# A change to a kernel

A Trainium2 kernel in Tile for eight cores. Each change is traced through the code before it is run; then its result is given, and at the end why.

## The inputs

From the reference program:

~~~python
kernel_name = 'mk_metaformer_d1_conv_nchw768_r4_2f63f2'
_drawn_inputs = setup_float32
def setup_float32(seed: int=0):
    np.random.seed(seed)
    _w = jnp.asarray
    def _rec_inputs():
        import jax
        import jax.numpy as jnp
        _gk = jax.random.key(0)
        x = -0.0002221 + 1 * jax.random.normal(jax.random.fold_in(_gk, 1), (8, 192, 16, 16), jnp.float32)
        return x
    x = _rec_inputs()
    def _L0_conv_setup():
        import jax, jax.numpy as jnp
        import numpy as np
        K = 7
        PAD = K // 2
        EPS = 1e-12
        def _offsets():
            offs = []
            offs += [(i, i) for i in range(K)]
            offs += [(i, K // 2) for i in range(K)]
            offs += [(i, K - 1 - i) for i in range(K)]
            offs += [(K // 2, i) for i in range(K)]
            return offs
        key = jax.random.key(0)
        k1, k2, k3 = jax.random.split(key, 3)
        B, C, H, W = (8, 192, 16, 16)
        OUT_C = 192
        feature = jax.random.normal(k1, (B, C, H, W), dtype=jnp.float32)
        conv_w = jax.random.normal(k2, (OUT_C, C + 4 * K), dtype=jnp.float32) * 0.02
        conv_b = jax.random.normal(k3, (OUT_C,), dtype=jnp.float32) * 0.02
        return {'feature': feature, 'conv_w': conv_w, 'conv_b': conv_b}
    _L0_conv_all = _L0_conv_setup()
    _L0_conv_in = {k: v for k, v in _L0_conv_all.items() if k in ('conv_w', 'conv_b')}
    del _L0_conv_all
    def _L0_ffn_setup():
        import jax, jax.numpy as jnp
        import numpy as np
        E = 8
        TOP_K = 2
        CAP_RATIO = 1.2
        key = jax.random.key(0)
        k1, k2, k3, k4 = jax.random.split(key, 4)
        B, L, D, H = (2, 512, 192, 512)
        x = jax.random.normal(k1, (B, L, D), dtype=jnp.float32)
        Wg = jax.random.normal(k2, (D, E), dtype=jnp.float32) * 0.02
        W1 = jax.random.normal(k3, (E, D, 2 * H), dtype=jnp.float32) * 0.02
        W2 = jax.random.normal(k4, (E, H, D), dtype=jnp.float32) * 0.02
        return {'x': x, 'Wg': Wg, 'W1': W1, 'W2': W2}
    _L0_ffn_all = _L0_ffn_setup()
    _L0_ffn_in = {k: v for k, v in _L0_ffn_all.items() if k in ('Wg', 'W1', 'W2')}
    del _L0_ffn_all
    return {'x': x, 'L0_conv_conv_w': _L0_conv_in['conv_w'], 'L0_conv_conv_b': _L0_conv_in['conv_b'], 'L0_ffn_Wg': _L0_ffn_in['Wg'], 'L0_ffn_W1': _L0_ffn_in['W1'], 'L0_ffn_W2': _L0_ffn_in['W2']}
def setup_float32(seed=0):
    import zlib
    import numpy as np
    out = dict(_drawn_inputs(seed))
    spreads = {}
    factors = {'L0_conv_conv_b': 2.894, 'L0_ffn_Wg': 5.361, 'L0_ffn_W1': 4.639, 'L0_ffn_W2': 4.642}
    for name, (base, spread) in spreads.items():
        noise = np.random.default_rng([zlib.crc32(name.encode()), seed]).standard_normal(out[name].shape)
        drawn = base * np.exp(spread * noise) if base else spread * noise
        out[name] = jnp.asarray(drawn.astype(out[name].dtype))
    for name, factor in factors.items():
        out[name] = (out[name] * factor).astype(out[name].dtype)
    return out
def setup_inputs():
    return {k: jnp.asarray(v).astype(jnp.bfloat16) for k, v in setup_float32(0).items()}
~~~

## The kernel

This version passes the check below.

~~~python
import numpy as np
import concourse.bass as bass
from concourse import mybir
from concourse.libnrt import PhysicalAddress, get_dma_mask_from_physical, logical_to_physical_core_id
F32 = mybir.dt.float32
BF16 = mybir.dt.bfloat16
U32 = mybir.dt.uint32
ALU = mybir.AluOpType
ACTF = mybir.ActivationFunctionType
POOL = mybir.EngineType.Pool
SP = mybir.EngineType.SP
ORDERED = {mybir.EngineType.PE, mybir.EngineType.DVE, mybir.EngineType.Activation, POOL}
B, C, HW = 8, 192, 256
E, H = 8, 512
CAP = 307
PAD = 52
S = 96
ND = 2
GROUPS = [list(range(8))]
def input_shard_spec():
    return {"x": (("core_a", "core_b", "hbm"), None, None, None)}
def offsets():
    K = 7
    o = [(i, i) for i in range(K)] + [(i, 3) for i in range(K)]
    o += [(i, K - 1 - i) for i in range(K)] + [(3, i) for i in range(K)]
    return [(r - 3, c - 3) for r, c in o]
def valid_table():
    t = np.zeros((128, 2, 28), np.float32)
    for blk in range(2):
        for p in range(128):
            h, w = divmod(blk * 128 + p, 16)
            for k, (dr, dc) in enumerate(offsets()):
                t[p, blk, k] = 0 <= h + dr < 16 and 0 <= w + dc < 16
    return t.reshape(128, 56)
def kernel(tc, ins, outs):
    nc = tc.nc
    x, out = ins["x"], outs[0]
    cw_d, cb_d = ins["L0_conv_conv_w"], ins["L0_conv_conv_b"]
    wg_d, w1_d, w2_d = ins["L0_ffn_Wg"], ins["L0_ffn_W1"], ins["L0_ffn_W2"]
    vt_d = nc.inline_tensor(valid_table(), name="valid_tab")
    with (
        tc.sbuf_pool(name="c", bufs=1) as cp,
        tc.sbuf_pool(name="wk", bufs=3) as wk,
        tc.psum_pool(name="ps", bufs=1) as ps,
        tc.manual_schedule(engines=ORDERED),
    ):
        def bank(i, shape, dtype, name):
            return ps.tile(shape, dtype, name=name, tag=f"b{i}")
        xc = cp.tile([96, 2, 256], BF16, name="xc")
        nc.sync.dma_start(xc[:], x[0].rearrange("(j p) h w -> p j (h w)", p=96))
        cw = cp.tile([96, 2, 220], BF16, name="cw")
        nc.scalar.dma_start(cw[:], cw_d.rearrange("(j p) c -> p j c", p=96))
        wcT = cp.tile([29, 192], BF16, name="wcT")
        nc.sync.dma_start(wcT[28:29, :], cb_d.rearrange("(a c) -> a c", a=1))
        vt = cp.tile([128, 2, 28], F32, name="vt")
        nc.sync.dma_start(vt[:], vt_d[:, :].rearrange("p (b k) -> p b k", b=2))
        w1, w2 = [], []
        def load_expert(e):
            a = cp.tile([128, 3, 512], BF16, name=f"w1_{e}")
            for hlf in range(2):
                nc.sync.dma_start(a[64 * hlf:64 * hlf + 64],
                                  w1_d[e, :, 512 * hlf:512 * hlf + 512].rearrange("(j p) f -> p j f", p=64))
            b = cp.tile([128, 4, 192], BF16, name=f"w2_{e}")
            nc.sync.dma_start(b[:], w2_d[e].rearrange("(p b) d -> p b d", b=4))
            w1.append(a)
            w2.append(b)
        wg = cp.tile([128, 2, 8], BF16, name="wg")
        load_expert(0)
        for e in range(1, E):
            load_expert(e)
            if e == 1:
                nc.sync.dma_start(wg[:, 0, :], wg_d[0:128, :])
                nc.sync.dma_start(wg[0:64, 1, :], wg_d[128:192, :])
        spin = cp.tile([1, 1], F32, name="spin")
        nc.vector.memset(spin[:], 0.0)
        nc.scalar.activation(spin[:], spin[:], ACTF.Silu)
        shift = cp.tile([128, 384], BF16, name="shift")
        nc.vector.memset(shift[:], 1.0)
        nc.gpsimd.affine_select(shift[:], shift[:], [[-1, 384]], ALU.is_equal, 0.0, base=128, channel_multiplier=1)
        ident = shift[:, 128:256]
        prods = cp.tile([96, 13, 2, PAD + 256], BF16, name="prods")
        nc.vector.memset(prods[:, :, :, 0:PAD], 0.0)
        neg1 = cp.tile([96, 96], BF16, name="neg1")
        nc.vector.memset(neg1[:], -1.0)
        cen = cp.tile([96, 96], BF16, name="cen")
        nc.vector.tensor_scalar(cen[:], ident[:96, :96], 192.0, -1.0, op0=ALU.mult, op1=ALU.add)
        ones = cp.tile([128, 256], BF16, name="ones")
        nc.vector.memset(ones[:], 1.0)
        mh = cp.tile([128, 4], F32, name="mh")
        nc.vector.memset(mh[:], -0.5)
        corrT = [cp.tile([29, 128], BF16, name=f"corrT{b}") for b in range(2)]
        for b in range(2):
            nc.vector.memset(corrT[b][:], 1.0)
        nc.gpsimd.memset(prods[:, :, :, PAD + 204:PAD + 256], 0.0)
        lo = cp.tile([128, 2, 256], BF16, name="lo")
        nc.gpsimd.memset(lo[:, :, 192:256], 0.0)
        iota8 = cp.tile([128, 8], F32, name="iota8")
        nc.gpsimd.iota(iota8[:], [[1, 8]], base=0, channel_multiplier=0, allow_small_or_imprecise_dtypes=True)
        def spin_pe(n, i):
            idle = bank(i, [128, 256], F32, "idle")
            for _ in range(n):
                nc.tensor.matmul(idle[:], ones[:, 0:128], ones[:], start=True, stop=True)
        cps = [bank(i, [96, 256], F32, f"cps{i}") for i in range(2)]
        for j in range(2):
            for i in range(2):
                nc.tensor.matmul(cps[j][:], (cen if i == j else neg1)[:], xc[:, i, :], start=(i == 0), stop=(i == 1))
        cc_ = cp.tile([96, 2, 256], BF16, name="cc_")
        nc.scalar.mul(cc_[:, 0, :], cps[0][:], 1.0 / 192)
        nc.vector.tensor_scalar(cc_[:, 1, :], cps[1][:], 1.0 / 192, None, op0=ALU.mult)
        for j in range(2):
            nc.scalar.activation(prods[:, 12, j, PAD:PAD + 256], cps[j][:], ACTF.Square, scale=1.0 / 192)
        WT = cp.tile([96, 2, 192], BF16, name="WT")
        wps = bank(3, [96, 2, 192], BF16, "wps")
        for oj in range(2):
            for j in range(2):
                nc.tensor.transpose(wps[:, j, 96 * oj:96 * oj + 96], cw[:, oj, 96 * j:96 * j + 96], ident[:96, :96])
        nc.scalar.copy(WT[:], wps[:])
        wcps = bank(4, [28, 192], BF16, "wcps")
        for oj in range(2):
            nc.tensor.transpose(wcps[:, 96 * oj:96 * oj + 96], cw[:, oj, 192:220], ident[:96, :96])
        X = [bank(i, [128, 192], F32, f"X{i}") for i in (2, 6)]
        for blk in range(2):
            for j in range(2):
                nc.tensor.matmul(X[blk][:, 96 * j:96 * j + 96], xc[:, j, 128 * blk:128 * blk + 128], ident[:96, :96],
                                 start=(j == 0), stop=True, skip_group_check=True)
        R0 = bank(5, [128, 4], F32, "R0")
        def window(k, n0, j):
            return prods[:, k, j, PAD + n0:PAD + n0 + 128]
        for blk in range(2):
            for j in range(2):
                nc.tensor.matmul(R0[:, 2 + blk:3 + blk], xc[:, j, 128 * blk:128 * blk + 128], ones[:96, 0:1],
                                 start=(j == 0), stop=(j == 1))
        for blk in range(2):
            for j in range(2):
                nc.tensor.matmul(R0[:, blk:blk + 1], window(12, 128 * blk, j), ones[:96, 0:1],
                                 start=(j == 0), stop=(j == 1))
        offs = offsets()
        flat = [dr * 16 + dc for dr, dc in offs]
        half = [(o, s) for o, s in enumerate(flat) if s > 0]
        index = {dd: o for o, dd in enumerate(offs)}
        pooled = [2, 5]
        def product(k):
            o, s = half[k]
            eng = nc.gpsimd if k in pooled else nc.vector
            eng.tensor_tensor(prods[:, k, :, PAD:PAD + 256 - s], cc_[:, :, 0:256 - s], cc_[:, :, s:256], ALU.mult)
        corr = [bank(1, [128, 28], F32, "corr0"), bank(5, [128, 28], F32, "corr1")]
        def product_sums(k, blk):
            o, s = half[k]
            neg = index[(-offs[o][0], -offs[o][1])]
            for col, n0 in ((o, 128 * blk), (neg, 128 * blk - s)):
                for j in range(2):
                    nc.tensor.matmul(corr[blk][:, col:col + 1], window(k, n0, j), ones[:96, 0:1],
                                     start=(j == 0), stop=(j == 1))
        def centre_sums(blk):
            for j in range(2):
                nc.tensor.matmul(corr[blk][:, 3:28:7], window(12, 128 * blk, j), ones[:96, 0:4],
                                 start=(j == 0), stop=(j == 1))
        order = [k for k in range(12) if k not in pooled]
        product(pooled[0])
        for k in order[:4]:
            product(k)
        pw = cp.tile([128, 2, 2], F32, name="pw")
        rq = cp.tile([128, 2, 2], F32, name="rq")
        nc.vector.tensor_scalar(pw[:, 0, :], R0[:, 0:2], 1.0 / 192, 1e-6, op0=ALU.mult, op1=ALU.add)
        nc.vector.tensor_copy(pw[:, 1, :], R0[:, 0:2])
        nc.gpsimd.tensor_tensor(rq[:].rearrange("p a b -> p (a b)"), pw[:].rearrange("p a b -> p (a b)"), mh[:],
                                ALU.pow)
        nm = cp.tile([128, 2], F32, name="nm")
        nc.vector.tensor_scalar(nm[:], R0[:, 2:4], -1.0 / 192, None, op0=ALU.mult)
        product(pooled[1])
        for k in order[4:8]:
            product(k)
        r = rq[:, 0, :]
        q = cp.tile([128, 2, 1], F32, name="q")
        qb = cp.tile([128, 2], BF16, name="qb")
        nrm = cp.tile([128, 2], F32, name="nrm")
        qv = cp.tile([128, 2, 28], F32, name="qv")
        nc.vector.scalar_tensor_tensor(q[:, :, 0], r, 1e12, rq[:, 1, :], ALU.mult, ALU.min)
        nc.vector.tensor_tensor(nrm[:], r, nm[:], ALU.mult)
        nc.vector.tensor_copy(qb[:], q[:, :, 0])
        product(order[8])
        nc.vector.tensor_tensor(qv[:], vt[:], q[:].to_broadcast([128, 2, 28]), ALU.mult)
        product(order[9])
        wsp = bank(3, [128, 192], F32, "wsp")
        for j in range(2):
            nc.tensor.matmul(wsp[:], ones[:96, 0:128], WT[:, j, :], start=(j == 0), stop=(j == 1))
        WX = bank(0, [128, 2, 192], F32, "WX")
        for blk in range(2):
            for j in range(2):
                nc.tensor.matmul(WX[:, blk, :], xc[:, j, 128 * blk:128 * blk + 128], WT[:, j, :],
                                 start=(j == 0), stop=(j == 1))
        centre_sums(0)
        for k in order[:5] + pooled[:1]:
            product_sums(k, 0)
        centre_sums(1)
        for k in order[:3]:
            product_sums(k, 1)
        ws = cp.tile([128, 192], F32, name="ws")
        nc.scalar.copy(ws[:], wsp[:])
        nc.scalar.copy(wcT[0:28, :], wcps[:])
        rwx = [cp.tile([128, 192], F32, name=f"rwx{b}") for b in range(2)]
        rws = [cp.tile([128, 192], F32, name=f"rws{b}") for b in range(2)]
        for blk in range(2):
            nc.scalar.mul(rwx[blk][:], WX[:, blk, :], rq[:, 0, blk:blk + 1])
            nc.scalar.mul(rws[blk][:], ws[:], nrm[:, blk:blk + 1])
            nc.gpsimd.tensor_tensor(rwx[blk][:], rwx[blk][:], rws[blk][:], ALU.add)
        for k in order[5:8]:
            product_sums(k, 0)
        qh = cp.tile([128, 2, 28], F32, name="qh")
        def shifted_q(blk, i):
            qs = bank(i, [128, 28], F32, "qs")
            for o, s in enumerate(flat):
                cross = s > 0 if blk == 0 else s < 0
                near = 128 + s
                far = s if blk == 0 else 256 + s
                nc.tensor.matmul(qs[:, o:o + 1], shift[:, near:near + 128], qb[:, blk:blk + 1], start=True,
                                 stop=not cross, skip_group_check=True)
                if cross:
                    nc.tensor.matmul(qs[:, o:o + 1], shift[:, far:far + 128], qb[:, 1 - blk:2 - blk], start=False,
                                     stop=True, skip_group_check=True)
            nc.vector.tensor_tensor(qh[:, blk, :], qs[:], qv[:, blk, :], ALU.mult)
        shifted_q(0, 7)
        for k in order[8:] + pooled[1:]:
            product_sums(k, 0)
        acc = cp.tile([128, 2, 192], F32, name="acc")
        st = cp.tile([128, 2, 6], F32, name="st")
        mv = cp.tile([128, 2, 2], F32, name="mv")
        r2 = [cp.tile([128, 1], F32, name=f"r2{b}") for b in range(2)]
        nmr = cp.tile([128, 2, 1], F32, name="nmr")
        xln = cp.tile([128, 2, 192], F32, name="xln")
        hh = [cp.tile([128, 256], BF16, name=f"hh{b}") for b in range(2)]
        xT = cp.tile([128, 3, 256], BF16, name="xT")
        lT = cp.tile([128, 2, 256], BF16, name="lT")
        corrm = [cp.tile([128, 28], BF16, name=f"corrm{b}") for b in range(2)]
        def corr_scale(blk):
            nc.vector.tensor_tensor(corrm[blk][:], corr[blk][:], qh[:, blk, :], ALU.mult)
        def corr_turn(blk):
            cT = bank(4 - blk, [28, 128], BF16, "cT")
            nc.tensor.transpose(cT[:], corrm[blk][:], ident)
            nc.scalar.copy(corrT[blk][0:28, :], cT[:])
        def corr_conv(blk):
            nc.tensor.matmul(X[blk][:], corrT[blk][:], wcT[:], start=False, stop=True, skip_group_check=True)
        def y_sum(blk):
            nc.vector.tensor_tensor(acc[:, blk, :], X[blk][:], rwx[blk][:], ALU.add)
        def y_stats(blk):
            nc.vector.bn_stats(st[:, blk, :], acc[:, blk, :])
            y_var(blk)
        def y_var(blk):
            nc.vector.bn_aggr(mv[:, blk, :], st[:, blk, :])
            nc.vector.tensor_scalar(r2[blk][:], mv[:, blk, 1:2], 1e-5, None, op0=ALU.add)
            nc.gpsimd.tensor_tensor(r2[blk][:], r2[blk][:], mh[:, 0:1], ALU.pow)
        def normalize(blk):
            for cols, src in ((slice(0, 192), slice(0, 192)), (slice(192, 256), slice(0, 64))):
                nc.vector.tensor_scalar(hh[blk][:, cols], acc[:, blk, src], mv[:, blk, 0:1], r2[blk][:],
                                        op0=ALU.subtract, op1=ALU.mult)
        def to_channels(blk, i):
            xTp = bank(i, [128, 3, 128], BF16, "xTp")
            for j in range(3):
                nc.tensor.transpose(xTp[:, j, :], hh[blk][:, 64 * j:64 * j + 128], ident)
            nc.vector.tensor_copy(xT[:, :, 128 * blk:128 * blk + 128], xTp[:])
        def low_parts(blk):
            nc.vector.scalar_tensor_tensor(nmr[:, blk, :], mv[:, blk, 0:1], -1.0, r2[blk][:], ALU.mult, ALU.mult)
            nc.scalar.activation(xln[:, blk, :], acc[:, blk, :], ACTF.Identity, bias=nmr[:, blk, :],
                                 scale=r2[blk][:])
            nc.gpsimd.tensor_tensor(lo[:, blk, 0:192], xln[:, blk, :], hh[blk][:, 0:192], ALU.subtract)
        def low_to_channels(blk):
            lTp = bank(5 + blk, [128, 2, 128], BF16, "lTp")
            for j in range(2):
                nc.tensor.transpose(lTp[:, j, :], lo[:, blk, 128 * j:128 * j + 128], ident)
            nc.scalar.copy(lT[:, :, 128 * blk:128 * blk + 128], lTp[:])
        nc.gpsimd.memset(wg[64:128, 1, :], 0.0)
        below = cp.tile([8, 8], BF16, name="below")
        nc.gpsimd.memset(below[:], 2.0)
        nc.gpsimd.affine_select(below[:], below[:], [[1, 8]], ALU.is_gt, 0.0, base=0, channel_multiplier=-1)
        tri = cp.tile([128, 128], BF16, name="tri")
        nc.gpsimd.memset(tri[:], 2.0)
        nc.gpsimd.affine_select(tri[:], tri[:], [[1, 128]], ALU.is_ge, 0.0, base=0, channel_multiplier=-1)
        nc.gpsimd.affine_select(tri[:], tri[:], [[1, 128]], ALU.not_equal, 1.0, base=0, channel_multiplier=-1)
        twos = cp.tile([128, 128], BF16, name="twos")
        nc.gpsimd.memset(twos[:], 2.0)
        slots = cp.tile([128, S], BF16, name="slots")
        nc.gpsimd.iota(slots[:], [[2, S]], base=1, channel_multiplier=0, allow_small_or_imprecise_dtypes=True)
        pid = nc.gpsimd.partition_id()
        lower = cp.tile([8, 1, 128], BF16, name="lower")
        nc.gpsimd.tensor_copy(lower[:], below[:, bass.ds(pid, 1)].unsqueeze(2).to_broadcast([8, 1, 128]))
        lgs = cp.tile([128, 2, 8], F32, name="lgs")
        mx = cp.tile([128, 2, 8], F32, name="mx")
        mi = cp.tile([128, 2, 8], U32, name="mi")
        mif = cp.tile([128, 2, 2, 1], F32, name="mif")
        oh = cp.tile([128, 4, 8], BF16, name="oh")
        ohv = oh[:].rearrange("p (b k) e -> p b (k e)", b=2)
        mine = cp.tile([1, 16], BF16, name="mine")
        every = cp.tile([8, 16], BF16, name="every")
        ohw = cp.tile([128, 4, 8], F32, name="ohw")
        wt = cp.tile([128, 2, 8], F32, name="wt")
        def logits():
            lg = bank(7, [128, 2, 8], F32, "lg")
            for blk in range(2):
                cols = slice(128 * blk, 128 * blk + 128)
                for j in range(2):
                    nc.tensor.matmul(lg[:, blk, :], xT[:, 2 * j, cols], wg[:, j, :], start=(j == 0), stop=False)
                for j in range(2):
                    nc.tensor.matmul(lg[:, blk, :], lT[:, j, cols], wg[:, j, :], start=False, stop=(j == 1))
            return lg
        def route(lg):
            nc.vector.tensor_copy(lgs[:], lg[:])
            for blk in range(2):
                nc.vector.max(mx[:, blk, :], lgs[:, blk, :])
            for blk in range(2):
                nc.vector.max_index(mi[:, blk, :], mx[:, blk, :], lgs[:, blk, :])
            nc.vector.tensor_copy(mif[:].rearrange("p b k o -> p b (k o)"), mi[:, :, 0:2])
            nc.vector.tensor_tensor(oh[:], iota8[:].unsqueeze(1).to_broadcast([128, 4, 8]),
                                    mif[:].rearrange("p b k o -> p (b k) o").to_broadcast([128, 4, 8]), ALU.is_equal)
        def counts():
            cntp = bank(7, [1, 16], F32, "cntp")
            for blk in range(2):
                nc.tensor.matmul(cntp[:], ones[:, 0:1], ohv[:, blk, :], start=(blk == 0), stop=(blk == 1))
            nc.scalar.copy(mine[:], cntp[:])
            with tc.collective(replica_groups=GROUPS, shared_outs=[every[:]], sems=1, stream="cnt") as cc:
                (recv,) = cc.sems
                inc = cc.remote_dma_broadcast_einops(every[:], mine[:], remote_sem=recv, repeat="R p f -> S (R p) f")
                cc.wait_inc(recv, inc, acquire=[every[:]])
        def route_weights():
            dd = cp.tile([128, 2, 1], F32, name="dd")
            nc.gpsimd.tensor_tensor(dd[:], mx[:, :, 0:1], mx[:, :, 1:2], ALU.subtract)
            th = cp.tile([128, 2, 1], F32, name="th")
            nc.scalar.activation(th[:], dd[:], ACTF.Tanh, scale=0.5)
            w12 = cp.tile([128, 2, 2, 1], F32, name="w12")
            nc.gpsimd.tensor_scalar(w12[:, :, 0, :], th[:], 0.5, 0.5, op0=ALU.mult, op1=ALU.add)
            nc.gpsimd.tensor_scalar(w12[:, :, 1, :], th[:], -0.5, 0.5, op0=ALU.mult, op1=ALU.add)
            nc.gpsimd.tensor_tensor(ohw[:], oh[:], w12[:].rearrange("p b k o -> p (b k) o").to_broadcast([128, 4, 8]),
                                    ALU.mult)
        rank = cp.tile([128, 2, 16], F32, name="rank")
        ranks = cp.tile([128, 2, 8], F32, name="ranks")
        wtb = cp.tile([128, 2, 8], BF16, name="wtb")
        flag = cp.tile([1, 1], U32, name="flag")
        def rank_tokens():
            rk = bank(7, [128, 2, 16], F32, "rk")
            for blk in range(2):
                nc.tensor.matmul(rk[:, blk, :], tri[:], ohv[:, blk, :], start=True, stop=(blk == 0))
                if blk:
                    nc.tensor.matmul(rk[:, blk, :], twos[:], ohv[:, 0, :], start=False, stop=True)
            nc.vector.tensor_copy(rank[:], rk[:])
            nc.vector.tensor_tensor(ranks[:], rank[:, :, 0:8], rank[:, :, 8:16], ALU.add)
        def overflow_flag():
            n8 = cp.tile([1, 8], F32, name="n8")
            top = cp.tile([1, 8], F32, name="top")
            nc.vector.tensor_tensor(n8[:], mine[:, 0:8], mine[:, 8:16], ALU.add)
            nc.vector.max(top[:], n8[:])
            nc.vector.tensor_copy(flag[:], top[:, 0:1])
        def capacity():
            low = bank(7, [128, 16], F32, "low")
            nc.tensor.matmul(low[:], lower[:, 0, :], every[:], start=True, stop=True)
            pos = cp.tile([128, 2, 16], F32, name="pos")
            nc.vector.tensor_tensor(pos[:], rank[:], low[:].unsqueeze(1).to_broadcast([128, 2, 16]), ALU.add)
            kw = cp.tile([128, 2, 16], F32, name="kw")
            nc.vector.scalar_tensor_tensor(kw[:], pos[:], float(2 * CAP - 1),
                                           ohw[:].rearrange("p (b k) e -> p b (k e)", b=2), ALU.is_le, ALU.mult)
            nc.vector.tensor_tensor(wt[:], kw[:, :, 0:8], kw[:, :, 8:16], ALU.add)
            nc.vector.tensor_copy(wtb[:], wt[:])
        fin = cp.tile([128, 2, 192], BF16, name="fin")
        oT = cp.tile([96, 2, 256], BF16, name="oT")
        land = cp.tile([96, 8, 2, 256], BF16, name="land")
        acts, ups = {}, {}
        def up_mm(e, parts, rhs, n, banks):
            ups[e] = []
            for (h0, h1), (gi, ui) in zip(parts, banks):
                g = bank(gi, [128, h1 - h0, n], F32, "g")
                u = bank(ui, [128, h1 - h0, n], F32, "u")
                ups[e].append((h0, h1, g, u))
                for hb in range(h0, h1):
                    for j in range(3):
                        for hlf, dst in ((1, u), (0, g)):
                            pp = slice(64 * hlf, 64 * hlf + 64)
                            nc.tensor.matmul(dst[:, hb - h0, :], w1[e % E][pp, (j + hlf) % 3, hb:512:4], rhs(pp, j),
                                             start=(j == 0), stop=(j == 2), tile_position=(64 * hlf, 0))
            acts[e] = wk.tile([128, 4, n], BF16, name="act", tag=f"act{n}", bufs=4)
        def silu(e):
            for i, (h0, h1, g, u) in enumerate(ups[e]):
                n = u.shape[2]
                sg = wk.tile([128, h1 - h0, n], BF16, name="sg", tag=f"sg{n}", bufs=4)
                nc.scalar.activation(sg[:], u[:], ACTF.Silu)
                ups[e][i] = (h0, h1, g, sg)
        def mult(e):
            for h0, h1, g, sg in ups.pop(e):
                nc.vector.tensor_tensor(acts[e][:, h0:h1, :], g[:], sg[:], ALU.mult)
        def up_all(d, gi, ui):
            cols = slice(128 * (d // E), 128 * (d // E) + 128)
            up_mm(d, [(0, 4)], lambda pp, j: xT[pp, j, cols], 128, [(gi, ui)])
        def down_all(d, y):
            for hb in range(4):
                nc.tensor.matmul(y, acts[d][:, hb, :], w2[d % E][:, hb, :], start=(hb == 0), stop=(hb == 3))
        pick = [cp.tile([128, 2, S], BF16, name=f"pick{e}") for e in range(E)]
        xg, put, outp = {}, {}, []
        def pick_slots(e):
            for blk in range(2):
                nc.vector.tensor_scalar(pick[e][:, blk, :], slots[:], ranks[:, blk, e:e + 1], None, op0=ALU.is_equal)
        def gather(e):
            xp = bank(2, [128, 3, S], F32, "xp")
            for j in range(3):
                for blk in range(2):
                    nc.tensor.matmul(xp[:, j, :], hh[blk][:, 64 * j:64 * j + 128], pick[e][:, blk, :],
                                     start=(blk == 0), stop=(blk == 1))
            pp = bank(7, [S, 2, 128], BF16, "pp")
            for blk in range(2):
                nc.tensor.transpose(pp[:, blk, :], pick[e][:, blk, :], ident)
            xg[e] = wk.tile([128, 3, S], BF16, name="xg", tag="xg", bufs=3)
            nc.vector.tensor_copy(xg[e][:], xp[:])
            put[e] = wk.tile([S, 2, 128], BF16, name="put", tag="put", bufs=4)
            nc.scalar.copy(put[e][:], pp[:])
        def up(e, parts=1):
            i = e % 2
            if parts == 1:
                up_mm(e, [(0, 4)], lambda pp, j: xg[e][pp, j, :], S, [(i, 3 + i)])
            else:
                up_mm(e, [(0, 2), (2, 4)], lambda pp, j: xg[e][pp, j, :], S, [(i, 3 + i), (1 - i, 4 - i)])
        yps, yss = {}, {}
        def down(e, half=None):
            d0, d1 = (0, 192) if half is None else (96 * half, 96 * half + 96)
            if not half:
                yss[e] = wk.tile([S, 192], BF16, name="ys", tag="ys", bufs=3)
                ws = wk.tile([S, 1], F32, name="ws", tag="ws", bufs=3)
                yps[e] = ws
            y = bank(5, [S, 256], F32, "y")
            if not half:
                for blk in range(2):
                    nc.tensor.matmul(y[:, 200:201], pick[e][:, blk, :], wtb[:, blk, e:e + 1],
                                     start=(blk == 0), stop=(blk == 1))
            for hb in range(4):
                nc.tensor.matmul(y[:, 0:d1 - d0], acts[e][:, hb, :], w2[e][:, hb, d0:d1],
                                 start=(hb == 0), stop=(hb == 3))
            if not half:
                nc.scalar.copy(yps[e][:], y[:, 200:201])
            nc.scalar.mul(yss[e][:, d0:d1], y[:, 0:d1 - d0], yps[e][:])
        def scatter(e, half=None):
            d = slice(0, 192) if half is None else slice(96 * half, 96 * half + 96)
            if not outp:
                outp.append(bank(6, [128, 2, 192], F32, "outp"))
            for blk in range(2):
                nc.tensor.matmul(outp[0][:, blk, d], put[e][:, blk, :], yss[e][:, d],
                                 start=(e == ND and blk == 0), stop=(e == E - 1), skip_group_check=True)
        ov = out.rearrange("b (j p) h w -> p b j (h w)", p=96)
        def finish(j, i):
            d = slice(96 * j, 96 * j + 96)
            nc.vector.tensor_tensor(fin[:, :, d], outp[0][:, :, d], acc[:, :, d], ALU.add)
            oTp = bank(i, [96, 2, 128], BF16, "oTp")
            for blk in range(2):
                nc.tensor.transpose(oTp[:, blk, :], fin[:, blk, d], ident)
            nc.scalar.copy(oT[:, j, :], oTp[:].rearrange("p b n -> p (b n)"))
        def give():
            with tc.collective(replica_groups=GROUPS, shared_outs=[land[:]], sems=2, stream="out") as cc:
                for arm in tc.SwitchCoreId([POOL, SP], n=128):
                    rank_ = arm.logical % 8
                    root = logical_to_physical_core_id(arm.logical - rank_, arm.node_id_4)
                    pa = PhysicalAddress.from_phys(root, node_id=arm.node_id_4)
                    mask = get_dma_mask_from_physical(arm.pa.phys, root)
                    if rank_:
                        for j in range(2):
                            cc.remote_dma(land[:, rank_, j, :], oT[:, j, :], remote_sem=cc.sems[j], pid=pa.pnc,
                                          routing_id=pa.rid, dma_engine_mask=mask)
                    else:
                        cc.wait_entry_barrier(synchronizes=[land[:]])
                        n = sum(get_dma_mask_from_physical(
                            logical_to_physical_core_id(arm.logical + k, arm.node_id_4), root).bit_count()
                            for k in range(1, 8))
                        for j in range(2):
                            nc.sync.dma_start(ov[:, 0, j, :], oT[:, j, :])
                            cc.wait_inc(cc.sems[j], n, acquire=[land[:, :, j, :]])
                            nc.sync.dma_start(ov[:, 1:8, j, :], land[:, 1:8, j, :])
        corr_scale(0)
        for k in order[3:6] + pooled[:1]:
            product_sums(k, 1)
        corr_turn(0)
        shifted_q(1, 3)
        corr_conv(0)
        y_sum(0)
        for k in order[6:] + pooled[1:]:
            product_sums(k, 1)
        corr_scale(1)
        spin_pe(2, 7)
        y_stats(0)
        corr_turn(1)
        spin_pe(2, 7)
        corr_conv(1)
        spin_pe(3, 7)
        normalize(0)
        y_sum(1)
        nc.vector.bn_stats(st[:, 1, :], acc[:, 1, :])
        to_channels(0, 7)
        spin_pe(3, 4)
        y_var(1)
        low_parts(0)
        up_all(0, 0, 3)
        silu(0)
        normalize(1)
        to_channels(1, 7)
        low_to_channels(0)
        up_all(1, 1, 4)
        low_parts(1)
        mult(0)
        silu(1)
        up_all(8, 2, 3)
        mult(1)
        low_to_channels(1)
        silu(8)
        lg = logits()
        up_all(9, 0, 4)
        route(lg)
        mult(8)
        silu(9)
        counts()
        rank_tokens()
        route_weights()
        mult(9)
        pick_slots(2)
        pick_slots(3)
        yd = cp.tile([128, 4, 192], F32, name="yd")
        for i, d in enumerate((0, 1, 8, 9)):
            y = bank(5 + i % 2, [128, 192], F32, "yd")
            down_all(d, y[:])
            nc.scalar.copy(yd[:, i, :], y[:])
        gather(2)
        gather(3)
        pick_slots(4)
        up(2)
        silu(2)
        mult(2)
        gather(4)
        pick_slots(5)
        up(3)
        silu(3)
        overflow_flag()
        capacity()
        mult(3)
        tmp = cp.tile([128, 192], F32, name="tmp")
        for i, d in enumerate((0, 1, 8, 9)):
            nc.gpsimd.tensor_scalar(tmp[:], yd[:, i, :], wt[:, d // E, d % E:d % E + 1], None, op0=ALU.mult)
            nc.gpsimd.tensor_tensor(acc[:, d // E, :], acc[:, d // E, :], tmp[:], ALU.add)
        for e in range(4, E - 1):
            down(e - 2)
            if e + 1 < E:
                gather(e + 1)
            if e > 4:
                scatter(e - 3)
            if e + 2 < E:
                pick_slots(e + 2)
            up(e)
            silu(e)
            mult(e)
        more = nc.values_load(flag[0:1, 0:1], engines=[mybir.EngineType.PE, mybir.EngineType.DVE,
                                                       mybir.EngineType.Activation], min_val=0, max_val=256)
        down(E - 3)
        scatter(E - 4)
        up(E - 1, parts=2)
        with tc.If(more > S):
            wo = cp.tile([128, 2, 8], F32, name="wo")
            nc.vector.scalar_tensor_tensor(wo[:], ranks[:], float(2 * S), wt[:], ALU.is_gt, ALU.mult)
            for blk in range(2):
                for e in range(ND, E):
                    pass
        silu(E - 1)
        mult(E - 1)
        down(E - 2)
        scatter(E - 3)
        down(E - 1, 0)
        down(E - 1, 1)
        scatter(E - 2)
        scatter(E - 1, 0)
        finish(0, 3)
        scatter(E - 1, 1)
        finish(1, 4)
        give()
~~~

## The check

Each version is built for the chip and then run in the instruction-level simulator with its race detector on. The run must end, and the outputs must be finite and agree with the reference within bounds. A version can fail by a data race, a semaphore race, a deadlock, NaN or inf, wrong values, a read of memory that it has not written, or a refusal by the build. The simulator fills memory that was never written with NaN and refuses most reads of bytes that still belong to an earlier tile. Tile gives a tile its slot at its first write; tiles of one tag take their slots in the order in which the code first writes them, while other ready work may be reordered; a deadlock over slots is found when the kernel is built.

## Change 1, to the kernel above

~~~diff
--- before.py
+++ after.py
@@ -10,6 +10,7 @@
 POOL = mybir.EngineType.Pool
 SP = mybir.EngineType.SP
 ORDERED = {mybir.EngineType.PE, mybir.EngineType.DVE, mybir.EngineType.Activation, POOL}
+BRANCH = {mybir.EngineType.PE, mybir.EngineType.DVE, mybir.EngineType.Activation}
 B, C, HW = 8, 192, 256
 E, H = 8, 512
 CAP = 307
@@ -250,6 +251,7 @@
             nc.vector.tensor_scalar(r2[blk][:], mv[:, blk, 1:2], 1e-5, None, op0=ALU.add)
             nc.gpsimd.tensor_tensor(r2[blk][:], r2[blk][:], mh[:, 0:1], ALU.pow)
         def normalize(blk):
+            nc.vector.scalar_tensor_tensor(nmr[:, blk, :], mv[:, blk, 0:1], -1.0, r2[blk][:], ALU.mult, ALU.mult)
             for cols, src in ((slice(0, 192), slice(0, 192)), (slice(192, 256), slice(0, 64))):
                 nc.vector.tensor_scalar(hh[blk][:, cols], acc[:, blk, src], mv[:, blk, 0:1], r2[blk][:],
                                         op0=ALU.subtract, op1=ALU.mult)
@@ -259,7 +261,6 @@
                 nc.tensor.transpose(xTp[:, j, :], hh[blk][:, 64 * j:64 * j + 128], ident)
             nc.vector.tensor_copy(xT[:, :, 128 * blk:128 * blk + 128], xTp[:])
         def low_parts(blk):
-            nc.vector.scalar_tensor_tensor(nmr[:, blk, :], mv[:, blk, 0:1], -1.0, r2[blk][:], ALU.mult, ALU.mult)
             nc.scalar.activation(xln[:, blk, :], acc[:, blk, :], ACTF.Identity, bias=nmr[:, blk, :],
                                  scale=r2[blk][:])
             nc.gpsimd.tensor_tensor(lo[:, blk, 0:192], xln[:, blk, :], hh[blk][:, 0:192], ALU.subtract)
@@ -358,7 +359,6 @@
                                            ohw[:].rearrange("p (b k) e -> p b (k e)", b=2), ALU.is_le, ALU.mult)
             nc.vector.tensor_tensor(wt[:], kw[:, :, 0:8], kw[:, :, 8:16], ALU.add)
             nc.vector.tensor_copy(wtb[:], wt[:])
-        fin = cp.tile([128, 2, 192], BF16, name="fin")
         oT = cp.tile([96, 2, 256], BF16, name="oT")
         land = cp.tile([96, 8, 2, 256], BF16, name="land")
         acts, ups = {}, {}
@@ -385,7 +385,7 @@
             for h0, h1, g, sg in ups.pop(e):
                 nc.vector.tensor_tensor(acts[e][:, h0:h1, :], g[:], sg[:], ALU.mult)
         def up_all(d, gi, ui):
-            cols = slice(128 * (d // E), 128 * (d // E) + 128)
+            cols = slice(128 * (d // E % 2), 128 * (d // E % 2) + 128)
             up_mm(d, [(0, 4)], lambda pp, j: xT[pp, j, cols], 128, [(gi, ui)])
         def down_all(d, y):
             for hb in range(4):
@@ -414,39 +414,35 @@
                 up_mm(e, [(0, 4)], lambda pp, j: xg[e][pp, j, :], S, [(i, 3 + i)])
             else:
                 up_mm(e, [(0, 2), (2, 4)], lambda pp, j: xg[e][pp, j, :], S, [(i, 3 + i), (1 - i, 4 - i)])
-        yps, yss = {}, {}
-        def down(e, half=None):
-            d0, d1 = (0, 192) if half is None else (96 * half, 96 * half + 96)
-            if not half:
-                yss[e] = wk.tile([S, 192], BF16, name="ys", tag="ys", bufs=3)
-                ws = wk.tile([S, 1], F32, name="ws", tag="ws", bufs=3)
-                yps[e] = ws
-            y = bank(5, [S, 256], F32, "y")
-            if not half:
+        yss = {}
+        def down(e, i=5):
+            y = bank(i, [S, 256], F32, "y")
+            for hb in range(4):
+                nc.tensor.matmul(y[:, 0:192], acts[e][:, hb, :], w2[e][:, hb, :], start=(hb == 0), stop=(hb == 3))
+            yss[e] = wk.tile([S, 192], BF16, name="ys", tag="ys", bufs=3)
+            nc.scalar.mul(yss[e][:], y[:, 0:192], wslot[:, e:e + 1])
+        wslot = cp.tile([S, E], F32, name="wslot")
+        def slot_weights(e0, e1):
+            wp = bank(7, [S, E], F32, "wp")
+            for e in range(e0, e1):
                 for blk in range(2):
-                    nc.tensor.matmul(y[:, 200:201], pick[e][:, blk, :], wtb[:, blk, e:e + 1],
+                    nc.tensor.matmul(wp[:, e:e + 1], pick[e][:, blk, :], wtb[:, blk, e:e + 1],
                                      start=(blk == 0), stop=(blk == 1))
-            for hb in range(4):
-                nc.tensor.matmul(y[:, 0:d1 - d0], acts[e][:, hb, :], w2[e][:, hb, d0:d1],
-                                 start=(hb == 0), stop=(hb == 3))
-            if not half:
-                nc.scalar.copy(yps[e][:], y[:, 200:201])
-            nc.scalar.mul(yss[e][:, d0:d1], y[:, 0:d1 - d0], yps[e][:])
-        def scatter(e, half=None):
-            d = slice(0, 192) if half is None else slice(96 * half, 96 * half + 96)
+            nc.scalar.copy(wslot[:, e0:e1], wp[:, e0:e1])
+        def scatter(e):
             if not outp:
-                outp.append(bank(6, [128, 2, 192], F32, "outp"))
-            for blk in range(2):
-                nc.tensor.matmul(outp[0][:, blk, d], put[e][:, blk, :], yss[e][:, d],
-                                 start=(e == ND and blk == 0), stop=(e == E - 1), skip_group_check=True)
+                outp.append(bank(6, [96, 2, 256], F32, "outp"))
+            for j in range(2):
+                nc.tensor.matmul(outp[0][:, j, :], yss[e][:, 96 * j:96 * j + 96],
+                                 put[e][:].rearrange("s b n -> s (b n)"), start=(e == ND and j == 0),
+                                 stop=(e == E - 1), skip_group_check=True)
+        accb = cp.tile([128, 2, 192], BF16, name="accb")
+        def scatter_acc():
+            for j in range(2):
+                for blk in range(2):
+                    nc.tensor.matmul(outp[0][:, j, 128 * blk:128 * blk + 128], accb[:, blk, 96 * j:96 * j + 96], ident,
+                                     start=False, stop=False, skip_group_check=True)
         ov = out.rearrange("b (j p) h w -> p b j (h w)", p=96)
-        def finish(j, i):
-            d = slice(96 * j, 96 * j + 96)
-            nc.vector.tensor_tensor(fin[:, :, d], outp[0][:, :, d], acc[:, :, d], ALU.add)
-            oTp = bank(i, [96, 2, 128], BF16, "oTp")
-            for blk in range(2):
-                nc.tensor.transpose(oTp[:, blk, :], fin[:, blk, d], ident)
-            nc.scalar.copy(oT[:, j, :], oTp[:].rearrange("p b n -> p (b n)"))
         def give():
             with tc.collective(replica_groups=GROUPS, shared_outs=[land[:]], sems=2, stream="out") as cc:
                 for arm in tc.SwitchCoreId([POOL, SP], n=128):
@@ -490,83 +486,97 @@
         spin_pe(3, 4)
         y_var(1)
         low_parts(0)
+        dense = [e + E * blk for blk in range(2) for e in range(ND)]
         up_all(0, 0, 3)
+        normalize(1)
+        low_parts(1)
         silu(0)
-        normalize(1)
         to_channels(1, 7)
         low_to_channels(0)
         up_all(1, 1, 4)
-        low_parts(1)
         mult(0)
+        low_to_channels(1)
         silu(1)
         up_all(8, 2, 3)
+        lg = logits()
+        route(lg)
+        up_all(9, 0, 4)
+        silu(8)
         mult(1)
-        low_to_channels(1)
-        silu(8)
-        lg = logits()
-        up_all(9, 0, 4)
-        route(lg)
-        mult(8)
-        silu(9)
         counts()
         rank_tokens()
+        silu(9)
+        pick_slots(2)
+        mult(8)
         route_weights()
+        yd = cp.tile([128, 4, 192], F32, name="yd")
+        def dense_down(i):
+            y = bank(5 + i % 2, [128, 192], F32, "yd")
+            down_all(dense[i], y[:])
+            nc.scalar.copy(yd[:, i, :], y[:])
+        dense_down(0)
+        dense_down(1)
+        gather(2)
         mult(9)
-        pick_slots(2)
         pick_slots(3)
-        yd = cp.tile([128, 4, 192], F32, name="yd")
-        for i, d in enumerate((0, 1, 8, 9)):
-            y = bank(5 + i % 2, [128, 192], F32, "yd")
-            down_all(d, y[:])
-            nc.scalar.copy(yd[:, i, :], y[:])
-        gather(2)
+        dense_down(2)
+        dense_down(3)
         gather(3)
         pick_slots(4)
         up(2)
         silu(2)
+        gather(4)
         mult(2)
-        gather(4)
+        capacity()
         pick_slots(5)
         up(3)
         silu(3)
-        overflow_flag()
-        capacity()
         mult(3)
         tmp = cp.tile([128, 192], F32, name="tmp")
-        for i, d in enumerate((0, 1, 8, 9)):
+        for i, d in enumerate(dense):
             nc.gpsimd.tensor_scalar(tmp[:], yd[:, i, :], wt[:, d // E, d % E:d % E + 1], None, op0=ALU.mult)
             nc.gpsimd.tensor_tensor(acc[:, d // E, :], acc[:, d // E, :], tmp[:], ALU.add)
         for e in range(4, E - 1):
+            if e == 4:
+                slot_weights(2, 5)
             down(e - 2)
-            if e + 1 < E:
-                gather(e + 1)
+            gather(e + 1)
+            slot_weights(e + 1, e + 2)
             if e > 4:
                 scatter(e - 3)
             if e + 2 < E:
                 pick_slots(e + 2)
+            if e == 5:
+                overflow_flag()
             up(e)
             silu(e)
             mult(e)
-        more = nc.values_load(flag[0:1, 0:1], engines=[mybir.EngineType.PE, mybir.EngineType.DVE,
-                                                       mybir.EngineType.Activation], min_val=0, max_val=256)
+        more = nc.values_load(flag[0:1, 0:1], engines=sorted(BRANCH, key=str), min_val=0, max_val=256)
         down(E - 3)
         scatter(E - 4)
         up(E - 1, parts=2)
+        down(E - 2)
+        scatter(E - 3)
+        silu(E - 1)
+        mult(E - 1)
         with tc.If(more > S):
             wo = cp.tile([128, 2, 8], F32, name="wo")
             nc.vector.scalar_tensor_tensor(wo[:], ranks[:], float(2 * S), wt[:], ALU.is_gt, ALU.mult)
             for blk in range(2):
                 for e in range(ND, E):
-                    pass
-        silu(E - 1)
-        mult(E - 1)
-        down(E - 2)
-        scatter(E - 3)
-        down(E - 1, 0)
-        down(E - 1, 1)
+                    d = 2 * E + E * blk + e
+                    up_all(d, 0, 3)
+                    silu(d)
+                    mult(d)
+                    y = bank(2, [128, 192], F32, "yo")
+                    down_all(d, y[:])
+                    nc.vector.scalar_tensor_tensor(acc[:, blk, :], y[:], wo[:, blk, e:e + 1], acc[:, blk, :],
+                                                   ALU.mult, ALU.add)
+        nc.scalar.copy(accb[:], acc[:])
+        down(E - 1, 2)
+        scatter_acc()
         scatter(E - 2)
-        scatter(E - 1, 0)
-        finish(0, 3)
-        scatter(E - 1, 1)
-        finish(1, 4)
+        scatter(E - 1)
+        nc.scalar.copy(oT[:, 0, :], outp[0][:, 0, :])
+        nc.vector.tensor_copy(oT[:, 1, :], outp[0][:, 1, :])
         give()
~~~

### Trace

1. The diff, in order.
 - `BRANCH`: a set of three engines, used in `values_load`.
 - `nmr` write moves from `low_parts` to `normalize` (DVE, SBUF).
 - `fin` and `finish` go, with their banks 3 and 4 at the end.
 - `up_all` columns become `d // E % 2`.
 - `down`: one pass of 192 columns, bank `i` (default 5), scale from `wslot`; tag `ws` goes.
 - `wslot` and `slot_weights` are new: bank 7, tile `wp`.
 - `scatter`: `outp` becomes [96, 2, 256] F32 in bank 6; `scatter_acc` and `accb` are new.
 - The main sequence is reordered: `low_parts(1)`, `low_to_channels(1)`, `logits`, `dense_down`, `gather`, `capacity`, `overflow_flag`.
 - The loop gains `slot_weights` calls; the `If` gets a body on banks 0, 3, 2; the tail writes `oT` from `outp`.

2. Does `nmr` exist before its reader? `normalize(0)` precedes `low_parts(0)` and `normalize(1)` precedes the moved `low_parts(1)`, both after `y_var`, which writes `mv` and `r2`. The ACT read of `nmr[:, blk, :]` follows its DVE write. Closed.

3. Banks through the dense part.
 - `up_all(0, 0, 3)` and `up_all(1, 1, 4)` take banks 0/3 and 1/4; `up_all(8, 2, 3)` needs bank 3 from `silu(0)`, earlier on ACT.
 - `low_to_channels(1)` fills `lT` block 1 before `logits`, in bank 6 after `X[1]` was read by `y_sum(1)`.
 - `up_all(9, 0, 4)` needs `mult(0)` and `silu(1)`, both issued earlier.
 - Bank 7 runs `xTp`, `lg`, `cntp`, `rk`, `pp2`; each is drained by a DVE or ACT copy placed before the next tile.
 - `dense` is 0, 1, 8, 9, and `dense_down` alternates banks 5 and 6. Each `mult` precedes its `dense_down`.
 Nothing in this stretch waits on a later instruction.

4. `gather(2)`, `gather(3)`, `gather(4)`, then `capacity`.
 - Bank 7: `pp2`, `pp3`, `pp4`, `low`; bank 2: `xp2`, `xp3`, `xp4`. The drains are `nc.vector.tensor_copy(xg[e][:], xp[:])` and `nc.scalar.copy(put[e][:], pp[:])`.
 - Tag `xg` has 3 slots, all filled here; tag `put` has 4 slots, three filled.
 - `low` waits for the `put4` copy, which has a free slot. Closed.

5. Loop trip e=4.
 - `slot_weights(2, 5)`: `wp` in bank 7 after `low` is read by the DVE for `pos`. Columns 2, 3, 4 each open with `start=(blk == 0)`. Does the next column's start spoil a finished one? The Trainium skill's PSUM page says the flag clears written-bits, not data, and each column is complete before the next starts. Harmless.
 - ACT writes `wslot[:, 2:5]` before `down(2)` scales by `wslot[:, 2:3]`, a [96, 1] F32 operand.
 - `gather(5)`: `pp5` after `wp` is copied; `xg5` takes the slot of `xg2`, whose readers were in `up(2)`; `put5` takes the fourth `put` slot.
 - `slot_weights(5, 6)`: bank 7 is released by the `put5` copy, which has a slot. Proceeds.

6. Loop trip e=5: same calls, with `put` full. Who holds its four slots? `put2`, `put3`, `put4`, `put5`. No `scatter` has been issued: `if e > 4:` skipped it at e=4.
 - `down(3)` passes.
 - `gather(6)`, PE side: `xp6` and `pp6` are written; bank 7 is free after the `wp` of trip 4 was copied.
 - `gather(6)`, ACT side: `nc.scalar.copy(put[e][:], pp[:])` is the first write of `put6`, and it is the fifth tile of `tag="put", bufs=4`. It needs the slot of `put2`. The last reader of `put2` is `scatter(2)`.
 - `slot_weights(e + 1, e + 2)` is `slot_weights(6, 7)`: its first matmul writes a new `wp` in tag `b7`, whose pool has `bufs=1`. The previous tile there is `pp6`, released only when the `put6` copy has read it.
 - `scatter(e - 3)` is `scatter(2)`, on PE, printed after `slot_weights(6, 7)`.

7. Can the circle open anywhere? The chain is: `wp` matmul (PE) waits for the `put6` copy (ACT); the `put6` copy waits for the `scatter(2)` matmuls (PE); those stand behind the `wp` matmul in PE program order. `tc.manual_schedule(engines=ORDERED)` names PE in `ORDERED`, so the printed order is the PE order. Could `scatter(2)` go ahead of it? Only if PE work were reordered, which that line excludes. Does another slot free? `put3` to `put5` are read by later scatters still. Is another bank used? `slot_weights` fixes `bank(7, ...)`. In the code before the change `down` put its weights in column 200 of its own bank 5 tile, so nothing on PE stood between `gather(6)` and `scatter(2)` that needed bank 7; `put6` simply waited for `scatter(2)`. The cycle is new and independent of timing.

8. The other places, briefly.
 - The transposed `scatter`: `outp` is 2 × 256 × 4 = 2048 bytes, one bank. `start` is set only for `e == ND and j == 0`; the j=1 half finds cleared bits and overwrites. Sound arithmetic: `yss` [96, 96] against `put` [96, 256] gives [96, 256].
 - `scatter_acc` multiplies `accb` by `ident`, giving the transposed `acc` with 128 columns each; `accb` is written by ACT first.
 - In the `If`, d is 16 + 8·blk + e, so `d // E % 2` is blk and `d % E` is e; indices are in range.
 - `overflow_flag` at e=5 still precedes `values_load`.
 - `oT` is written by ACT and DVE from `outp` before `give()`; neither source tile nor shape disagrees.

9. Weighing. No data fault was found in the arithmetic or in the new reads. The one fault is the slot cycle at e=5 between tag `put` (4 slots), tag `b7` (1 slot) and PE order. It holds on every schedule that keeps PE in printed order and is met when slots are assigned at build. The forecast is a deadlock, found before any value is computed.

Verdict before the run: it deadlocks (chance of passing: 5 in 100).

### Result

The version deadlocked.

~~~text
concourse.bass_interp.DeadlockException: Deadlock detected!
Tile wp_967 (needed by I-968, InstMatmult from kernel.py::429) is waiting for a slot of tag 'b7' of pool 'ps' (bufs=1); all of that tag's slots are held by pp_960.
Tile put_965 (needed by I-966, InstTensorCopy from kernel.py::410) is waiting for a slot of tag 'put' (without tag= or offset=, a tile's tag is its name) of pool 'wk' (bufs=4); all of that tag's slots are held by put_755, put_784, put_829, put_908.
If the tiles on a line above must be live at the same time, raise bufs= for their tag or give some of them another tag.
Core 0, ins I-969, InstMatmult from kernel.py::429 deadlocked waiting for instruction I-968, InstMatmult from kernel.py::429 to start in instruction I-969
Core 0, ins I-970, InstTensorCopy from kernel.py::431 deadlocked waiting for instruction I-969, InstMatmult from kernel.py::429 to complete in instruction I-970
Core 0, ins I-970, InstTensorCopy from kernel.py::431 deadlocked waiting for instruction I-966, InstTensorCopy from kernel.py::410 to start in instruction I-970
Core 0, ins I-972, InstMatmult from kernel.py::436 deadlocked waiting for instruction I-969, InstMatmult from kernel.py::429 to start in instruction I-972
Core 0, ins I-973, InstMatmult from kernel.py::436 deadlocked waiting for instruction I-972, InstMatmult from kernel.py::436 to start in instruction I-973
Core 0, ins I-983, InstMatmult from kernel.py::375 deadlocked waiting for instruction I-973, InstMatmult from kernel.py::436 to start in instruction I-983
Core 0, ins I-984, InstMatmult from kernel.py::375 deadlocked waiting for instruction I-983, InstMatmult from kernel.py::375 to start in instruction I-984
Core 0, ins I-985, InstMatmult from kernel.py::375 deadlocked waiting for instruction I-984, InstMatmult from kernel.py::375 to start in instruction I-985
Core 0, ins I-986, InstMatmult from kernel.py::375 deadlocked waiting for instruction I-984, InstMatmult from concourse/kernel
~~~

## Trying a fix

Steps 6 and 7 found this fault. `wp_967` needs tag `b7`, held by `pp_960`; its reader, the copy into `put_965`, needs a slot freed only by `scatter(2)`, queued behind `wp_967` on PE. Issuing that scatter before `slot_weights` breaks the circle without another buffer.

~~~diff
--- before.py
+++ after.py
@@ -542,7 +542,7 @@
             down(e - 2)
             gather(e + 1)
-            slot_weights(e + 1, e + 2)
             if e > 4:
                 scatter(e - 3)
+            slot_weights(e + 1, e + 2)
             if e + 2 < E:
                 pick_slots(e + 2)
~~~

At e=5 `scatter(2)` needs only `put2` and `yss[2]`, both already written, so `put6` gets its slot and bank 7 drains before `wp`. At e=6 `scatter(3)` does the same for `put7`. Tags `ys`, `xg` and `act96` also close, and no space is added. What remains is what the deadlock hid: the new `If` body on three engines, the transposed accumulation and the extra bfloat16 rounding in `accb`. These look sound, so a pass is likely. Chance of passing: 85 in 100.

The patched version passed the check.

The run confirms that issuing the scatter before `slot_weights` cures the deadlock; the patched version was not run on a chip. It takes no extra buffer, and gives up only issuing the weight matmuls ahead of that scatter. The forecast says `scatter(2)` "needs only `put2` and `yss[2]`"; it also needs bank 6 for `outp`, freed once ACT has copied the last dense tile. The run does not show that the `If` body was entered.

## Why change 1 failed

The rule comes from the code and the message: a slot frees only after its tile's last access, here a read, and PE, which `manual_schedule` lists, may not reorder. The earlier passing kernel also ran `gather(e + 1)` before `scatter(e - 3)` with four `put` slots. Its weights went to column 200 of bank 5, so PE met no bank 7 request between the two.

On a chip. The build stops while the instructions are being ordered, so no program exists and nothing reaches a chip.

The trace in hindsight. The forecast was right, by the true cause. Steps 6 and 7 decided it, and they hold. The result settles that PE order is kept and that the build stops at this cycle. Step 8's arithmetic for `scatter`, `scatter_acc` and the `If` body is not tested by the deadlock; the patched version keeps those lines, so its pass supports what its inputs exercise.

To carry over. When a change adds the first write of a tile whose tag has all its slots held, find the reads that must free a slot. If such a read belongs to an instruction that must itself write a tile of another full tag, count that tag's live tiles too. Then see whether the read that frees the second tag stands behind the new write in the order of an in-order engine; if it does, nothing in that circle can start.
